# A change to a kernel

A Trainium2 kernel in raw Bass. Each change is traced through the code before it is run; then its result is given, and at the end why.

## The inputs

From the reference program:

~~~python
kernel_name = 'mk_decoder_preln_d1_seqx_r2_029c3d'
~~~

The reference program's inputs, by name, type and shape:

~~~text
x: float32 [4, 1024, 512]
ctx_1024: float32 [4, 1024, 512]
L0_attn_Wqkv: float32 [512, 1536]
L0_attn_bqkv: float32 [1536]
L0_attn_Wout: float32 [512, 512]
L0_attn_bout: float32 [512]
L0_xattn_wq: float32 [512, 512]
L0_xattn_bq: float32 [512]
L0_xattn_wk: float32 [512, 512]
L0_xattn_bk: float32 [512]
L0_xattn_wv: float32 [512, 512]
L0_xattn_bv: float32 [512]
L0_xattn_wo: float32 [512, 512]
L0_xattn_bo: float32 [512]
L0_xattn_pos_bias: float32 [1024, 1024]
L0_xattn_gamma: float32 [512]
L0_xattn_beta: float32 [512]
L0_xattn_w1: float32 [512, 2048]
L0_xattn_b1: float32 [2048]
L0_xattn_w2: float32 [2048, 512]
L0_xattn_b2: float32 [512]
L0_ffn_w1: float32 [2048, 512]
L0_ffn_conv_w: float32 [2048, 1, 3]
L0_ffn_conv_b: float32 [2048]
L0_ffn_w2: float32 [512, 2048]
~~~

## The kernel

This version passes the check below. Parts that the changes do not touch are left out, as marked.

~~~python
import math
from contextlib import ExitStack
import concourse.bass as bass
from concourse import mybir
F32 = mybir.dt.float32
F32R = mybir.dt.float32r
BF16 = mybir.dt.bfloat16
I32 = mybir.dt.int32
ALU = mybir.AluOpType
ACT = mybir.ActivationFunctionType
AX = mybir.AxisListType
P = 128
B, T, D = 4, 1024, 512
HEADS, DH = 16, 32
HID = 2048
N = B * T
KB = D // P
TB = T // P
HALF = 512
# ... lines 20 to 26 stand in the diff
        return ctx.enter_context(nc.psum_tensor(f"{stage}_{name}", shape, dt))
    semaphores = []
# ... lines 29 to 35 stand in the diff
    return sb, ps, sem
def past(engine, sem, value):
    if not (isinstance(value, int) and value <= 0):
        engine.wait_ge(sem, value)
def half_of(rows, n):
    return rows.rearrange("(n t p) d -> n p t d", p=P, t=HT)[bass.ds(n, 1)].rearrange("a p t d -> p (a t) d")
def tile_of(rows, i):
    return rows.rearrange("(n p) d -> n p d", p=P)[bass.ds(i, 1)].rearrange("a p d -> p (a d)")
# ... lines 44 to 61 left out
    for _ in range(4):
# ... lines 63 to 67 left out
def project_qkv(nc, x, Wqkv, bqkv, ffn_w1, ffn_w2, qk_parts, v_rows, w1T_parts, w2T_parts, w_mean):
# ... lines 69 to 79 left out
    with ExitStack() as ctx:
        sb, ps, sem = memory(nc, ctx, "qkv")
# ... lines 82 to 90 left out
        w_raw = sb("w_raw", [P, KB, W3])
        w_hi = sb("w_hi", [P, KB, W3], F32R)
        w_lo = sb("w_lo", [P, KB, W3], F32R)
# ... lines 94 to 97 left out
        x_in = sb("x_in", [P, 2, HT, D])
# ... lines 99 to 123 left out
        w_loaded = [sem(f"w_loaded{c}") for c in range(KB)]
        bias_loaded = sem("bias_loaded")
        bias_ready = sem("bias_ready")
        w_hi_ready = sem("w_hi_ready")
        w_lo_ready = [sem(f"w_lo_ready{c}") for c in range(KB)]
        ident_step = sem("ident_step")
        x_loaded = [sem(f"x_loaded{h}") for h in range(2)]
# ... lines 131 to 150 left out
        with nc.Block() as block:
            @block.sync
            def _(sp):
                sp.dma_start(x_in[:, 0], x_half[0]).then_inc(x_loaded[0], 16)
                for c in range(KB):
                    sp.dma_start(w_raw[:, c], w_rows[:, c]).then_inc(w_loaded[c], 16)
                sp.dma_start(x_in[:, 1], x_half[1]).then_inc(x_loaded[1], 16)
                def pair(b, last):
                    for h in range(2):
                        n = b * 2 + h
                        if not last:
                            sp.wait_ge(norm_ready, (n + 1) * HT)
                            sp.dma_start(x_in[:, h], x_half[bass.ds(n + 2, 1)].rearrange("a p t d -> p (a t) d"))\
                              .then_inc(x_loaded[h], 16)
# ... lines 165 to 183 left out
            def _(pool):
# ... lines 185 to 189 left out
                for c in (1, 3):
                    pool.wait_ge(w_hi_ready, c + 1)
                    pool.tensor_tensor(w_lo[:, c], w_raw[:, c], w_hi[:, c].bitcast(F32), ALU.subtract).then_inc(w_lo_ready[c], 1)
# ... lines 193 to 234 left out
            def _(pe):
# ... lines 236 to 259 left out
                def products(n, h, weights):
                    for f in range(PER_HALF):
# ... lines 262 to 267 left out
                        for c in range(KB):
                            if f == 0:
                                pe.wait_ge(w_lo_ready[c], 1)
# ... lines 271 to 295 left out
            def _(act):
# ... lines 297 to 335 left out
                def round_w(c):
                    act.wait_ge(w_loaded[c], 16)
                    act.copy(w_hi[:, c], w_raw[:, c]).then_inc(w_hi_ready, 1)
# ... lines 339 to 349 left out
            def _(dve):
                dve.sem_inc(acc_read, ACC)
                dve.sem_inc(xlo_ready, 2)
                def normalise(n, h):
                    s0 = n * STEPS
                    for t in range(HT):
                        dve.bn_stats(stats[:, h, t], x_in[:, h, t]).then_inc(stat_step, 1)
# ... lines 357 to 362 left out
                    for t in range(HT):
                        dve.tensor_scalar(normed[:, h, t], x_in[:, h, t], moments[:, h, t, 0:1],
                                          rstd[:, h, t:t + 1], ALU.subtract, ALU.mult).then_inc(norm_ready, 1)
                def split_x(n, h):
                    for c in range(KB):
# ... lines 368 to 370 left out
                        dve.tensor_tensor(xT_lo[:, h, c], turned[:, c % 2], xT_hi[:, h, c].bitcast(F32),
                                          ALU.subtract).then_inc(xlo_ready, 1)
# ... lines 373 to 398 left out
                def pair(b, last, weights):
                    for h in range(2):
# ... lines 401 to 404 left out
                        for f in range(PER_HALF):
# ... lines 406 to 410 left out
                            if f == (LATE if late else 1) and not last:
                                dve.wait_ge(turned_ready, (n + 1) * KB)
                                dve.wait_ge(x_loaded[h], (b + 2) * 16)
                                normalise(n + 2, h)
                def split_w(c):
                    dve.wait_ge(w_hi_ready, c + 1)
                    dve.tensor_tensor(w_lo[:, c], w_raw[:, c], w_hi[:, c].bitcast(F32), ALU.subtract).then_inc(w_lo_ready[c], 1)
                dve.wait_ge(x_loaded[0], 16)
# ... lines 419 to 424 left out
                dve.wait_ge(x_loaded[1], 16)
                normalise(1, 1)
                pair(0, False, False)
                mean_weights()
# ... lines 429 to 435 stand in the diff
    G = T // QG
    NG = HEADS // GH
    SLOPE = 2.0 ** -(2.0 ** -(math.log2(HEADS) - 3))
    PER_GROUP = GH * JT
    UNITS = G * PER_GROUP
# ... lines 441 to 445 left out
    with ExitStack() as ctx:
        sb, ps, sem = memory(nc, ctx, "attend")
# ... lines 448 to 487 left out
        rdenT_ready = sem("rdenT_ready")
        out_ready = sem("out_ready")
# ... lines 490 to 495 stand in the diff
        o_dram = o_parts.rearrange("b g p s t -> (b g) p s t")
        def split(i):
# ... lines 498 to 500 left out
        def exists(turn, group, back):
            return not (isinstance(turn, int) and turn * G + group < back)
# ... lines 503 to 507 left out
        def final(turn):
            return isinstance(turn, int) and turn == TURNS - 1
        with nc.Block() as block:
            @block.sync
            def _(sp):
                def body(turn):
                    first = isinstance(turn, int) and turn == 0
                    for h in range(GH):
                        if not first:
                            sp.wait_ge(scores_ready, turn * UNITS - PER_GROUP + JT * (h + 1))
                        rows = slice(h * DH, (h + 1) * DH)
                        for stack, dram, order in ((k_stack, k_dram, (0, 0, 1)), (q_stack, q_dram, (0, 1, 0))):
                            for r, s in enumerate(order):
                                sp.dma_start(stack[r * DH:(r + 1) * DH, h].bitcast(F32),
                                             dram[bass.ds(turn, 1), rows, s].rearrange("a p t -> p (a t)"))\
                                  .then_inc(qk_loaded[h], 16)
                    for c in range(TB):
                        if not first:
# ... lines 526 to 534 stand in the diff
                identity(pool, ident[:, :], ident_step)
                pool.wait_ge(setup_step, HEADS)
                for b in range(1, B):
# ... lines 538 to 540 left out
                def tables(turn):
                    first = isinstance(turn, int) and turn == 0
                    if not first:
# ... lines 544 to 547 left out
                    for h in range(GH):
                        if not first:
# ... lines 550 to 553 left out
                                           ALU.mult).then_inc(table_ready, 1)
                def low_part(turn, qg):
                    group = turn * G + qg - 2
# ... lines 557 to 564 stand in the diff
                turns(pool, body)
                low_part(TURNS, 0)
                low_part(TURNS, 1)
            @block.tensor
            def _(pe):
                pe.wait_ge(ident_step, 2)
                def score(turn, i):
# ... lines 572 to 575 left out
                    if not (isinstance(u, int) and u < 2):
                        pe.wait_ge(probs_ready, u - 1)
                    queries = slice(qg * QG + j * P, qg * QG + (j + 1) * P)
                    for k in range(T // HALF):
                        last = pe.matmul(scores[:, i % 2, k * HALF:(k + 1) * HALF], q_stack[:, h, queries],
                                         k_stack[:, h, k * HALF:(k + 1) * HALF], start=True, stop=True)
                    last.then_inc(scores_ready, 1)
                def turn_probs(turn, i):
                    u = turn * UNITS + i
                    pe.wait_ge(probs_ready, u + 1)
                    for x in range(2):
                        if not (isinstance(u, int) and u == 0):
# ... lines 588 to 592 left out
                def times_v(turn, qg, c):
# ... lines 594 to 601 left out
                    for h in range(GH):
                        rows = slice(h * DH, (h + 1) * DH)
# ... lines 604 to 634 left out
            def _(act):
                def exp(turn, i):
# ... lines 637 to 641 left out
                    if i % PER_GROUP == 0 and exists(turn, qg, 2):
                        act.wait_ge(rden_ready, turn * G + qg - 1)
                    act.activation(probs[:, i % 2], scores[:, i % 2], ACT.Exp, bias=neg_max[:, i % 4:i % 4 + 1],
                                   scale=-1.0, accum_out=den[:, qg % 2, j, h:h + 1]).then_inc(probs_ready, 1)
                def copy(turn, i, x):
                    qg, h, j = split(i)
                    act.wait_ge(turned_ready[x], turn * UNITS + i + 1)
                    if i % PER_GROUP == 0 and exists(turn, qg, 2):
                        act.wait_ge(pv_step, (turn * G + qg - 1) * TB)
                    act.copy(probsT[:, qg % 2, x * HB:(x + 1) * HB, h, j * P:(j + 1) * P], turned[:, x]).then_inc(copied[x], 1)
                def round_out(turn, qg):
                    group = turn * G + qg - 2
                    act.wait_ge(out_ready, group + 1)
                    if not (isinstance(group, int) and group == 0):
                        act.wait_ge(out_stored, group * 16)
                    act.copy(out_parts[:, 0], out_full[:, :]).then_inc(out_hi_ready, 1)
                def store_out(turn, qg):
# ... lines 659 to 661 left out
                    act.dma_start(o_dram[bass.ds(to, 1), :, :, tg * QG:(tg + 1) * QG].rearrange("a p s t -> p (a s) t"),
                                  out_parts[:, :, :].bitcast(F32)).then_inc(out_stored, 16)
                def copy_den(turn, qg):
                    act.wait_ge(den_turned_ready, turn * G + qg)
# ... lines 666 to 691 left out
                act.wait_ge(out_stored, TURNS * G * 16)
            @block.vector
            def _(dve):
# ... lines 695 to 707 left out
                def copy(turn, i):
                    qg, h, j = split(i)
                    dve.wait_ge(turned_ready[1], turn * UNITS + i + 1)
                    if i % PER_GROUP == 0 and exists(turn, qg, 2):
                        dve.wait_ge(pv_step, (turn * G + qg - 1) * TB)
                    dve.tensor_copy(probsT[:, qg % 2, HB:TB, h, j * P:(j + 1) * P], turned[:, 1]).then_inc(copied[1], 1)
                def before(turn, i):
                    qg, k = i // PER_GROUP, i % PER_GROUP
                    if k == 0 and exists(turn, qg, 2):
                        group = turn * G + qg - 2
                        dve.wait_ge(rdenT_ready, group + 1)
                        if not (isinstance(group, int) and group == 0):
# ... lines 720 to 722 left out
                    if k == 1 and exists(turn, qg, 1):
                        group = turn * G + qg - 1
                        dve.wait_ge(probs_ready, (group + 1) * PER_GROUP)
                        if not (isinstance(group, int) and group == 0):
# ... lines 727 to 731 left out
                def body(turn):
                    for i in range(UNITS):
                        if not (final(turn) and i + 1 >= UNITS):
                            maximum(*shifted(turn, i, 1))
                        if not (isinstance(turn, int) and turn == 0 and i == 0):
# ... lines 737 to 739 left out
                        before(turn, i)
                maximum(0, 0)
                turns(dve, body)
# ... lines 743 to 749 stand in the diff
    GROUP = 32
    STACK = 3 * GROUP
    assert NH == TB
# ... lines 753 to 769 stand in the diff
        emb_bo = sb("emb_bo", [P, 2, D])
        stats = sb("stats", [P, HT, 6])
        moments = sb("moments", [P, HT, 2])
# ... lines 773 to 775 left out
        eT_hi = sb("eT_hi", [P, KB, HALF], F32R)
        eT_lo = sb("eT_lo", [P, KB, HALF], F32R)
# ... lines 778 to 787 left out
        w_raw = kT[:, :, :].rearrange("p (i a) (b n) -> p i (a b) n", i=2, n=D)
# ... lines 789 to 792 left out
        turned = ps("turned", [P, 2, HALF])
        acc = ps("acc", [P, HT, HALF])
        band_turned = ps("band_turned", [P, HALF])
        w_loaded = [sem(f"w_loaded{i}") for i in range(2)]
        biases_loaded = sem("biases_loaded")
        w_hi_ready, w_lo_ready = sem("w_hi_ready"), sem("w_lo_ready")
        ident_step = sem("ident_step")
        o_loaded, x_loaded, ctx_loaded = sem("o_loaded"), sem("x_loaded"), sem("ctx_loaded")
        x_biased = sem("x_biased")
        out_ready, k_ready, v_ready, q_ready = (sem(f"{m}_ready") for m in NAMES)
        out_read, k_read, v_read, q_read = (sem(f"{m}_read") for m in NAMES)
# ... lines 804 to 840 left out
        with nc.Block() as block:
            @block.sync
            def _(sp):
                def load(n, b, h):
                    past(sp, out_ready, n * HT)
                    for g in range(KB):
                        sp.dma_start(o_in[:, g].bitcast(F32), o_parts[bass.ds(b, 1), g, :, :, h * HALF:(h + 1) * HALF]
                                     .rearrange("a p s t -> p (a s) t")).then_inc(o_loaded, 16)
                    past(sp, out_read, n * HT)
                    sp.dma_start(x_in[:, :, :], half_of(x, n)).then_inc(x_loaded, 16)
                def load_ctx(n):
                    past(sp, emb_ready, n * HT)
                    sp.dma_start(ctx_in[:, :, :], half_of(ctx_rows, n)).then_inc(ctx_loaded, 16)
                def store(n):
                    sp.wait_ge(norm_ready, (n + 1) * HT)
                    sp.dma_start(half_of(x1_rows, n), x1[:, :, :]).then_inc(x1_stored, 16)
                    for t in range(HT):
                        sp.wait_ge(bo_added, n * HT + t + 1)
                        sp.dma_start(tile_of(emb_rows, n * HT + t), emb_bo[:, t % 2]).then_inc(emb_stored[t % 2], 16)
                def load_band(t):
                    past(sp, band_turned_ready, t - 1)
                    near, cols = near_columns(t)
                    sp.dma_start(band[:, t % 2, cols], pos_bias[t * P:(t + 1) * P, near[0] * P:(near[-1] + 1) * P])\
                      .then_inc(band_loaded[t % 2], 16)
                def store_band(t):
                    sp.wait_ge(ew_lo_ready, 2 * (t + 1))
# ... lines 867 to 878 stand in the diff
                load_ctx(1)
                def step(n, h, more, b):
                    if more == 2:
                        load(n + 2, b + 1, h)
# ... lines 883 to 890 left out
                    if h == 1:
                        for tile, cols, ready, stored in ((kT, ek_cols, ek_ready, ek_stored), (vT, ekv_cols, ekv_ready, ekv_stored)):
# ... lines 893 to 896 left out
                        sp.dma_start(sum_cols[bass.ds(b, 1)].rearrange("a i c p t -> p (a i c) t"),
# ... lines 898 to 901 left out
                sp.dma_start(e0_rows, e0_stack[:, :].bitcast(F32)).then_inc(e0_stored, 16)
# ... lines 903 to 913 left out
            def _(pool):
                for tile, vector in ((bias_out, bout), (bias_o, bo), (bias_q, bq)):
                    pool.dma_start(tile[:, :], row(vector, 0, D)).then_inc(biases_loaded, 16)
                with nc.allow_non_contiguous_dma(reason="small bias vectors"):
                    for tile, vector in ((bias_k, bk), (bias_v, bv)):
                        pool.dma_start(tile[:, :], columns(vector, 0, D)).then_inc(biases_loaded, 16)
# ... lines 920 to 926 stand in the diff
                    pool.wait_ge(ctx_loaded, (n + 1) * 16)
                    for t in range(HT):
                        i = n * HT + t
# ... lines 930 to 959 left out
            def _(pe):
# ... lines 961 to 965 left out
                def by_rows(hi, lo, m):
                    return [pair for c in range(KB) for pair in
                            ((hi(c), w_hi[m][:, c]), (hi(c), w_lo[m][:, c]), (lo(c), w_hi[m][:, c]))]
                def by_columns(hi, lo, m, cols):
# ... lines 970 to 976 stand in the diff
                        elif not (isinstance(n, int) and n == 0):
                            pe.wait_ge(q_read, (n - 2) * HT + t + 1)
                        toks = slice(t * P, (t + 1) * P)
                        product(acc[:, t], by_rows(lambda c: o_in[:, c, 0, toks], lambda c: o_in[:, c, 1, toks], "out"), out_ready)
# ... lines 981 to 987 left out
                def step(n, h, more, b):
                    if more:
                        out_products(n + 1)
                    hi, lo = lambda c: eT_hi[:, c], lambda c: eT_lo[:, c]
# ... lines 992 to 998 stand in the diff
                        else:
# ... lines 1000 to 1011 stand in the diff
                        product(acc[:, t], by_rows(lambda c: hi(c)[:, toks], lambda c: lo(c)[:, toks], "q"), q_ready)
                    turn_band(n)
                    if more:
                        turn(n + 1, (h + 1) % 2)
                def turn_band(t):
                    pe.wait_ge(far_ready, t + 1)
                    past(pe, ew_lo_ready, 2 * t)
                    for c in range(ADJ):
# ... lines 1020 to 1035 stand in the diff
                    for c in range(KB):
                        act.wait_ge(turned_ready, n * KB + c + 1)
                        act.copy(eT_hi[:, c], turned[:, c % 2]).then_inc(ehi_ready, 1)
                def step(n, h, more, b):
                    for tile, bias, ready, read, stored in ((kT, bias_k, k_ready, k_read, ek_stored),
# ... lines 1041 to 1045 left out
                        for f in range(KB):
                            act.wait_ge(ready, n * KB + f + 1)
                            act.activation(tile[:, f, h * HALF:(h + 1) * HALF], acc[:, f], ACT.Identity,
# ... lines 1049 to 1057 left out
                    for t in range(HT):
# ... lines 1059 to 1063 left out
                        act.dma_start(tile_of(expq_rows, i), expq[:, t % 2]).then_inc(expq_stored[t % 2], 16)
# ... lines 1065 to 1071 left out
                round_w(3, NAMES[3])
                steps(act, step)
            @block.vector
# ... lines 1075 to 1081 stand in the diff
                    s0 = n * STEPS
                    past(dve, x1_stored, n * 16)
                    for t in range(HT):
                        i = n * HT + t
                        dve.wait_ge(x_biased, i + 1)
                        dve.wait_ge(out_ready, i + 1)
                        dve.tensor_tensor(x1[:, t], acc[:, t], x_in[:, t], ALU.add).then_inc(out_read, 1)
                        dve.wait_ge(out_read, i + 1)
                        dve.bn_stats(stats[:, t], x1[:, t]).then_inc(stat_step, 1)
                    dve.wait_ge(stat_step, s0 + HT)
                    dve.sem_inc(wait_taken, 1)
                    for t in range(HT):
                        dve.bn_aggr(moments[:, t], stats[:, t]).then_inc(stat_step, 1)
                    dve.wait_ge(stat_step, s0 + 2 * HT)
                    rsqrt(dve, moments[:, :, 1], rstd[:, :], nt_half[:, :], nt_square[:, :], stat_step, s0 + 2 * HT)
                    past(dve, turned_ready, n * KB)
                    past(dve, bo_added, n * HT)
                    for t in range(HT):
                        dve.tensor_scalar(emb[:, t], x1[:, t], moments[:, t, 0:1], rstd[:, t:t + 1],
                                          ALU.subtract, ALU.mult).then_inc(norm_ready, 1)
# ... lines 1102 to 1108 left out
                def step(n, h, more, b):
# ... lines 1110 to 1136 left out
                    dve.tensor_tensor(ewT_lo[:, n % 2], band_turned[:, 0:ADJ * P], ewT_hi[:, n % 2].bitcast(F32), ALU.subtract)\
                        .then_inc(ew_lo_ready, 1)
                    part = e0_stack[GROUP:2 * GROUP, n * P:(n + 1) * P]
                    dve.tensor_tensor(part, band_turned[GROUP:2 * GROUP, ADJ * P:], part.bitcast(F32), ALU.subtract).then_inc(ew_lo_ready, 1)
                    if h == 1:
                        for f in range(KB):
                            dve.wait_ge(v_read, n * KB + f + 1)
                            dve.wait_ge(ek_ready, b * KB + f + 1)
                            dve.tensor_tensor(vT[:, f], vT[:, f], kT[:, f], ALU.mult).then_inc(ekv_ready, 1)
                        for f in range(KB):
# ... lines 1147 to 1155 stand in the diff
                steps(dve, step)
def mix_out(nc, ewT_parts, e0_rows, wo, gamma, beta, emb_rows, expq_rows, ek_cols, ekv_cols, sum_cols, a_rows):
    ADJ = 3
# ... lines 1159 to 1165 left out
    with ExitStack() as ctx:
        sb, ps, sem = memory(nc, ctx, "mix_out")
# ... lines 1168 to 1174 left out
        w_hi = sb("w_hi", [P, KB, D], F32R)
        w_lo = sb("w_lo", [P, KB, D], F32R)
# ... lines 1177 to 1190 left out
        w_raw = z[:, 0]
# ... lines 1192 to 1206 left out
        w_hi_ready, w_lo_ready = sem("w_hi_ready"), sem("w_lo_ready")
# ... lines 1208 to 1239 left out
        with nc.Block() as block:
            @block.sync
            def _(sp):
                def load_ew(t):
                    near = adjacent(t)
                    cols = slice((near[0] - t + 1) * P, (near[-1] - t + 2) * P)
                    for i, tile in enumerate((ewT_hi, ewT_lo)):
                        sp.dma_start(tile[:, t, cols].bitcast(F32), ewT_parts[t, :, i, cols]).then_inc(ew_loaded[t], 16)
# ... lines 1248 to 1252 left out
                def load_sums(b):
                    past(sp, sums_copied, b * 3)
                    sp.dma_start(sums_in[:, :, :, :].rearrange("p i c t -> p (i c) t"),
                                 sum_cols[bass.ds(b, 1)].rearrange("a i c p t -> p (a i c) t")).then_inc(sums_loaded, 16)
                def load_rows(b, t):
                    past(sp, read["den"], b * TB + t - 3)
                    sp.dma_start(expq_in[:, t % 4], tile_of(expq_rows, b * TB + t)).then_inc(expq_loaded[t % 4], 16)
                    past(sp, read["out"], b * TB + t - 3)
                    sp.dma_start(emb_in[:, t % 4], tile_of(emb_rows, b * TB + t)).then_inc(emb_loaded[t % 4], 16)
# ... lines 1262 to 1273 left out
                sp.dma_start(e0_stack[:, :].bitcast(F32), e0_rows).then_inc(e0_loaded, 16)
# ... lines 1275 to 1278 left out
                sp.dma_start(w_raw, wo.rearrange("(c p) n -> p c n", p=P)).then_inc(loaded, 16)
# ... lines 1280 to 1283 left out
            def _(pool):
# ... lines 1285 to 1296 left out
                def split_e(b, t, i):
# ... lines 1298 to 1300 left out
                    pool.tensor_tensor(e_lo[:, t, i], e_full[:, i], e_hi[:, t, i].bitcast(F32), ALU.subtract).then_inc(e_lo_ready, 1)
                def scale_and_shift(b, h, tiles):
# ... lines 1303 to 1309 left out
                    if HT - 1 in tiles:
                        pool.wait_ge(shifted, (n + 1) * HT)
                        pool.sem_inc(wait_taken, 1)
                        pool.dma_start(half_of(a_rows, n), z[:, h]).then_inc(stored[h], 16)
# ... lines 1314 to 1336 left out
                pool.dma_start(half_of(a_rows, 2 * B - 1), z[:, 1]).then_inc(stored[1], 16)
# ... lines 1338 to 1340 left out
            def _(pe):
# ... lines 1342 to 1390 left out
                def out_product(b, s):
                    t = s - LAG
                    pe.wait_ge(y_lo_ready, b * TB + t + 1)
                    if isinstance(t, int) and isinstance(b, int) and b == 0 and t == 0:
                        pe.wait_ge(w_lo_ready, 1)
# ... lines 1396 to 1425 left out
            def _(act):
# ... lines 1427 to 1442 left out
                def body(b, first, more):
                    for s in range(TB):
# ... lines 1445 to 1450 left out
                        if first and s == 0:
                            act.wait_ge(loaded, 16)
                            act.copy(w_hi[:, :, :], w_raw).then_inc(w_hi_ready, 1)
# ... lines 1454 to 1463 left out
            def _(dve):
                def split_sums(b):
                    for i in range(2):
                        dve.wait_ge(sums_hi, b * 2 + i + 1)
                        part = sums[2 * GROUP:STACK, i]
                        dve.tensor_tensor(part, sum_acc[2 * GROUP:STACK, i], part.bitcast(F32), ALU.subtract).then_inc(sums_split, 1)
                def split_y(b, t):
                    dve.wait_ge(y_hi_ready, b * TB + t + 1)
                    dve.tensor_tensor(yT_lo[:, t % 2], turned[:, 0], yT_hi[:, t % 2].bitcast(F32), ALU.subtract).then_inc(y_lo_ready, 1)
# ... lines 1473 to 1484 left out
                def residual(b, t):
# ... lines 1486 to 1496 left out
                    if k == HT - 1:
# ... lines 1498 to 1505 left out
                        else:
                            for j in range(HT):
                                dve.tensor_scalar(z[:, h, j], z[:, h, j], moments[:, j, 0:1], rstd[:, j:j + 1],
                                                  ALU.subtract, ALU.mult).then_inc(norm_ready, 1)
                def finish_last(h):
                    for j in range(HT):
                        dve.scalar_tensor_tensor(out=z[:, h, j], in0=z[:, h, j], scalar=moments[:, j, 0:1], in1=gamma_row[:, :],
                                                 op0=ALU.subtract, op1=ALU.mult).then_inc(last_scaled, 1)
# ... lines 1514 to 1517 left out
                def body(b, first, more):
                    for s in range(TB):
                        if not (first and s < LAG):
                            split_y(b, s - LAG)
                        if first and s == 1:
                            dve.wait_ge(w_hi_ready, 1)
                            dve.tensor_tensor(w_lo[:, :, :], w_raw, w_hi[:, :, :].bitcast(F32), ALU.subtract).then_inc(w_lo_ready, 1)
# ... lines 1525 to 1536 left out
def cross_ffn(nc, w1, b1, w2, b2, gamma, beta, a_rows, x1_rows, w_mean, x2_rows, xq_parts, x_units):
# ... lines 1538 to 1549 left out
    with ExitStack() as ctx:
        sb, ps, sem = memory(nc, ctx, "cross_ffn")
# ... lines 1552 to 1588 left out
        w_loaded = [sem(f"w_loaded{i}") for i in range(2)]
        rows_loaded = sem("rows_loaded")
        w_hi_ready, w_lo_ready = sem("w_hi_ready"), sem("w_lo_ready")
# ... lines 1592 to 1626 left out
        with nc.Block() as block:
            @block.sync
            def _(sp):
                def load_a(n, h):
                    past(sp, out_read, (n - 1) * HT)
                    sp.dma_start(a_in[:, h], half_of(a_rows, n)).then_inc(a_loaded[h], 16)
                load_a(0, 0)
                for k in range(CHUNKS):
                    past(sp, w_lo_ready, 2 * k - 1)
                    sp.dma_start(w1_raw[:, :, :], w1[:, k * W:(k + 1) * W].rearrange("(c p) n -> p c n", p=P))\
                        .then_inc(w_loaded[0], 16)
                    past(sp, w_lo_ready, 2 * k)
                    sp.dma_start(w2_raw[:, :, :], w2[k * W:(k + 1) * W, :].rearrange("(c p) n -> p c n", p=P))\
                        .then_inc(w_loaded[1], 16)
                def store(n):
                    sp.wait_ge(x2_ready, (n + 1) * HT)
                    sp.dma_start(half_of(x2_rows, n), z[:, :, :]).then_inc(stored, 16)
                def step(n, h, more, b):
                    if more:
                        load_a(n + 1, 1 - h)
                    if isinstance(n, int) and n == 0:
                        sp.wait_ge(w_lo_ready, 2 * CHUNKS)
# ... lines 1649 to 1670 left out
            def _(pool):
# ... lines 1672 to 1688 left out
            def _(pe):
# ... lines 1690 to 1710 left out
                def w2_product(n, j):
                    if isinstance(n, int) and n == 0 and j % (HB // CHUNKS) == 0:
                        pe.wait_ge(w_lo_ready, 2 * (j // (HB // CHUNKS)) + 2)
# ... lines 1714 to 1749 left out
            def _(act):
                def round_w(k):
                    for i, (hi, _, raw) in enumerate(chunk(k)):
                        act.wait_ge(w_loaded[i], (k + 1) * 16)
                        act.copy(hi, raw).then_inc(w_hi_ready, 1)
# ... lines 1755 to 1794 left out
            def _(dve):
                dve.sem_inc(alo_ready, 2)
                dve.wait_ge(rows_loaded, 4 * 16)
                def split_w(k):
                    for i, (hi, lo, raw) in enumerate(chunk(k)):
                        dve.wait_ge(w_hi_ready, 2 * k + i + 1)
                        dve.tensor_tensor(lo, raw, hi.bitcast(F32), ALU.subtract).then_inc(w_lo_ready, 1)
                def split_a(n):
                    for c in range(KB):
                        dve.wait_ge(ahi_ready, n * KB + c + 1)
                        dve.tensor_tensor(aT_lo[:, c], turned[:, c % 2], aT_hi[:, c].bitcast(F32), ALU.subtract).then_inc(alo_ready, 1)
# ... lines 1806 to 1812 left out
                def norm(n):
# ... lines 1814 to 1823 left out
                    for t in range(HT):
                        dve.scalar_tensor_tensor(out=z[:, t], in0=z[:, t], scalar=moments[:, t, 0:1], in1=gamma_row[:, :],
                                                 op0=ALU.subtract, op1=ALU.mult).then_inc(scaled, 1)
# ... lines 1827 to 1843 left out
                def quantise_x(n, t):
# ... lines 1845 to 1847 left out
                    dve.tensor_scalar(xn[:, :], z[:, t], x_moments[:, t, 0:1], x_rstd[:, t:t1], ALU.subtract, ALU.mult).then_inc(x_step, 1)
# ... lines 1849 to 1888 left out
def quantised_ffn(nc, w1T_parts, conv_w, conv_b, w2T_parts, w_mean, x2_rows, xq_parts, x_units, out_rows):
# ... lines 1890 to 1895 left out
    with ExitStack() as ctx:
        sb, ps, sem = memory(nc, ctx, "quantised_ffn")
# ... lines 1898 to 1925 left out
        w_loaded = [sem(f"w_loaded{i}") for i in range(2)]
# ... lines 1927 to 1957 left out
        with nc.Block() as block:
            @block.sync
            def _(sp):
# ... lines 1961 to 1969 left out
                sp.dma_start(w1T[:, :, :], w1T_parts.rearrange("k p n -> p k n")).then_inc(w_loaded[0], 16)
                sp.dma_start(w2T[:, :, :], w2T_parts.rearrange("f p n -> p f n")).then_inc(w_loaded[1], 16)
# ... lines 1972 to 1985 left out
            def _(pool):
# ... lines 1987 to 2017 left out
            def _(pe):
# ... lines 2019 to 2067 left out
                pe.wait_ge(w_loaded[0], 16)
                pe.wait_ge(w_loaded[1], 16)
                sequences(pe, body)
            @block.scalar
            def _(act):
# ... lines 2073 to 2112 left out
            def _(dve):
# ... lines 2114 to 2139 left out
                def dequantise(b, f):
# ... lines 2141 to 2144 left out
                    for s in range(2):
                        dve.wait_ge(h_ready, i * 2 + s + 1)
                        dve.tensor_tensor(y[:, f % 2, 1 + s * HALF:1 + (s + 1) * HALF], big[:, (f % 2) * 2 + s],
                                          unit_row[:, b % 2, s * HALF:(s + 1) * HALF], ALU.mult).then_inc(y_ready, 1)
# ... lines 2149 to 2178 left out
def decoder_layer(nc, x, ctx_1024, attn_Wqkv, attn_bqkv, attn_Wout, attn_bout, wq, bq, wk, bk, wv, bv, wo, bo, pos_bias,
# ... lines 2180 to 2182 left out
    def rows(tensor):
        return tensor.rearrange("b t d -> (b t) d")
    qk_parts = dram("qk_parts", [2, B, KB, P, 2, T])
    v_rows = dram("v_rows", [B, KB, T, P])
    o_parts = dram("o_parts", [B, KB, P, 2, T])
    x1_rows, emb_rows, expq_rows = (dram(name, [N, D]) for name in ("x1_rows", "emb_rows", "expq_rows"))
    ek_cols, ekv_cols = dram("ek_cols", [B, KB, P, T]), dram("ekv_cols", [B, KB, P, T])
    sum_cols = dram("sum_cols", [B, 2, KB, P, TB])
    a_rows, x2_rows = dram("a_rows", [N, D]), dram("x2_rows", [N, D])
    ewT_parts, e0_rows = dram("ewT_parts", [TB, P, 2, 3 * P]), dram("e0_rows", [96, T])
    xq_parts, x_units = dram("xq_parts", [N // P, P, D], BF16), dram("x_units", [N])
    w1T_parts, w2T_parts = dram("w1T_parts", [KB, P, HID], BF16), dram("w2T_parts", [HID // P, P, D], BF16)
# ... lines 2195 to 2203 stand in the diff
INPUTS = ["x", "ctx_1024", "L0_attn_Wqkv", "L0_attn_bqkv", "L0_attn_Wout", "L0_attn_bout",
          "L0_xattn_wq", "L0_xattn_bq", "L0_xattn_wk", "L0_xattn_bk", "L0_xattn_wv", "L0_xattn_bv",
          "L0_xattn_wo", "L0_xattn_bo", "L0_xattn_pos_bias", "L0_xattn_gamma", "L0_xattn_beta",
# ... lines 2207 to 2221 left out
~~~

## The check

Each version is built for the chip and then run in the instruction-level simulator with its race detector on. The run must end, and the outputs must be finite and agree with the reference within bounds. A version can fail by a data race, a semaphore race, a deadlock, NaN or inf, wrong values, a read of memory that it has not written, or a refusal by the build. The simulator fills memory that was never written with NaN and refuses most reads of bytes that still belong to an earlier tile.

## Change 1, to the kernel above

~~~diff
--- before.py
+++ after.py
@@ -20,7 +20,7 @@
 HT = HALF // P
 EPS = 1e-5
 RSQRT_SEED = float(0x5F3759DF)
-def memory(nc, ctx, stage):
+def memory(nc, ctx, stage, own=True):
     def sb(name, shape, dt=F32):
         return ctx.enter_context(nc.sbuf_tensor(f"{stage}_{name}", shape, dt))
     def ps(name, shape, dt=F32):
@@ -29,7 +29,8 @@
     def clear_semaphores():
         nc.clear_and_free_semaphores(semaphores)
         nc.all_engine_barrier()
-    ctx.callback(clear_semaphores)
+    if own:
+        ctx.callback(clear_semaphores)
     def sem(name):
         semaphores.append(nc.alloc_semaphore(f"{stage}_{name}"))
         return semaphores[-1]
@@ -429,7 +430,7 @@
                 for b in range(1, B - 1):
                     pair(b, False, True)
                 pair(B - 1, True, False)
-def attend(nc, qk_parts, v_rows, o_parts):
+def attend(nc, qk_parts, v_rows, o_parts, x, Wout, first):
     GH = P // DH
     QG = 2 * P
     JT = QG // P
@@ -490,6 +491,8 @@
         out_hi_ready = sem("out_hi_ready")
         out_lo_ready = sem("out_lo_ready")
         out_stored = sem("out_stored")
+        wout_loaded, wout_step = sem("wout_loaded"), sem("wout_step")
+        first_loaded = sem("first_loaded")
         q_dram = qk_parts[0].rearrange("b g p s t -> (b g) p s t")
         k_dram = qk_parts[1].rearrange("b g p s t -> (b g) p s t")
         v_dram = v_rows.rearrange("b g (c p) d -> (b g) p c d", p=P)
@@ -526,9 +529,18 @@
                             sp.wait_ge(pv_step, (turn * G - 1) * TB + c + 1)
                         sp.dma_start(v_in[:, c], v_dram[bass.ds(turn, 1), :, c].rearrange("a p d -> p (a d)"))\
                           .then_inc(v_loaded[c], 16)
+                def load_first():
+                    sp.wait_ge(wout_step, 2)
+                    sp.dma_start(first["x_in"][:, :, :], half_of(x, 0)).then_inc(first_loaded, 16)
+                    sp.wait_ge(out_stored, KB * G * 16)
+                    for g in range(KB):
+                        sp.dma_start(first["o_in"][:, g].bitcast(F32), o_parts[0, g, :, :, 0:HALF]).then_inc(first_loaded, 16)
                 turns(sp, body)
+                load_first()
+                sp.wait_ge(first_loaded, (KB + 1) * 16)
             @block.gpsimd
             def _(pool):
+                pool.dma_start(first["x_in"][:, :, :], Wout.rearrange("(c p) n -> p c n", p=P)).then_inc(wout_loaded, 16)
                 pool.iota(offsets[:, :], pattern=[[1, SPAN]], base=P - T, channel_multiplier=-1).then_inc(offsets_ready, 1)
                 for h in range(HEADS):
                     pool.memset(slopes[:, h // GH, h % GH:h % GH + 1], SLOPE ** h).then_inc(setup_step, 1)
@@ -557,8 +569,18 @@
                     pool.wait_ge(out_hi_ready, group + 1)
                     pool.tensor_tensor(out_parts[:, 1], out_full[:, :], out_parts[:, 0].bitcast(F32), ALU.subtract)\
                         .then_inc(out_lo_ready, 1)
+                def split_wout():
+                    raw = first["x_in"][:, :, :]
+                    pool.wait_ge(wout_loaded, 16)
+                    pool.tensor_copy(first["w_hi"][:, :, :], raw).then_inc(wout_step, 1)
+                    pool.wait_ge(wout_step, 1)
+                    pool.tensor_tensor(first["w_lo"][:, :, :], raw, first["w_hi"][:, :, :].bitcast(F32), ALU.subtract).then_inc(wout_step, 1)
                 def body(turn):
                     tables(turn)
+                    if isinstance(turn, int) and turn == 0:
+                        split_wout()
+                    if isinstance(turn, int) and turn == 0:
+                        split_wout()
                     for qg in range(G):
                         if exists(turn, qg, 2):
                             low_part(turn, qg)
@@ -743,7 +765,7 @@
                 for i in range(PER_GROUP):
                     before(TURNS, i)
                 before(TURNS, PER_GROUP)
-def mix_in(nc, x, ctx_rows, o_parts, Wout, bout, wq, bq, wk, bk, wv, bv, bo, x1_rows, emb_rows, expq_rows, ek_cols, ekv_cols, sum_cols, pos_bias, ewT_parts, e0_rows):
+def mix_in(nc, x, ctx_rows, o_parts, first_in, bout, wq, bq, wk, bk, wv, bv, bo, x1_rows, emb_rows, expq_rows, ek_cols, ekv_cols, sum_cols, pos_bias, ewT_parts, e0_rows):
     STEPS = 2 * HT + RSQRT_STEPS
     NH = 2 * B
     ADJ = 3
@@ -753,17 +775,17 @@
     with ExitStack() as ctx:
         sb, ps, sem = memory(nc, ctx, "mix_in")
         NAMES = ("out", "k", "v", "q")
-        SOURCES = dict(out=Wout, k=wk, v=wv, q=wq)
-        w_hi = {m: sb(f"w{m}_hi", [P, KB, D], F32R) for m in NAMES}
-        w_lo = {m: sb(f"w{m}_lo", [P, KB, D], F32R) for m in NAMES}
+        SOURCES = dict(k=wk, v=wv, q=wq)
+        w_hi = {m: sb(f"w{m}_hi", [P, KB, D], F32R) for m in NAMES[1:]}
+        w_lo = {m: sb(f"w{m}_lo", [P, KB, D], F32R) for m in NAMES[1:]}
+        w_hi["out"], w_lo["out"] = first_in["w_hi"], first_in["w_lo"]
+        o_in, x_in = first_in["o_in"], first_in["x_in"]
         bias_out = sb("bias_out", [P, D])
         bias_o = sb("bias_o", [P, D])
         bias_q = sb("bias_q", [P, D])
         bias_k = sb("bias_k", [P, KB])
         bias_v = sb("bias_v", [P, KB])
         ident = sb("ident", [P, P])
-        o_in = sb("o_in", [P, KB, 2, HALF], F32R)
-        x_in = sb("x_in", [P, HT, D])
         ctx_in = sb("ctx_in", [P, HT, D])
         x1 = sb("x1", [P, HT, D])
         emb = sb("emb", [P, HT, D])
@@ -867,12 +889,9 @@
                     for i, tile in enumerate((ewT_hi, ewT_lo)):
                         near, cols = near_columns(t)
                         sp.dma_start(ewT_parts[t, :, i, cols], tile[:, t % 2, cols].bitcast(F32)).then_inc(ew_stored[t % 2], 16)
-                sp.dma_start(w_raw[:, 0], SOURCES["out"].rearrange("(c p) n -> p c n", p=P)).then_inc(w_loaded[0], 16)
-                load(0, 0, 0)
-                sp.wait_ge(o_loaded, KB * 16)
                 load_ctx(0)
                 for i, m in enumerate(NAMES[1:], 1):
-                    past(sp, w_lo_ready, i - 1)
+                    past(sp, w_lo_ready, i - 2)
                     sp.dma_start(w_raw[:, i % 2], SOURCES[m].rearrange("(c p) n -> p c n", p=P)).then_inc(w_loaded[i % 2], 16)
                 load(1, 0, 1)
                 store(0)
@@ -920,7 +939,7 @@
                 identity(pool, ident[:, :], ident_step)
                 pool.wait_ge(biases_loaded, 5 * 16)
                 def bias_x(n):
-                    pool.wait_ge(x_loaded, (n + 1) * 16)
+                    past(pool, x_loaded, n * 16)
                     for t in range(HT):
                         pool.tensor_tensor(x_in[:, t], x_in[:, t], bias_out[:, :], ALU.add).then_inc(x_biased, 1)
                 def embed(n):
@@ -970,7 +989,7 @@
                     return [pair for c in range(KB) for pair in
                             ((w_hi[m][:, c, cols], hi(c)), (w_lo[m][:, c, cols], hi(c)), (w_hi[m][:, c, cols], lo(c)))]
                 def out_products(n):
-                    pe.wait_ge(o_loaded, (n + 1) * KB * 16)
+                    past(pe, o_loaded, n * KB * 16)
                     for t in range(HT):
                         if isinstance(n, int) and n == 1:
                             pe.wait_ge(out_read, t + 1)
@@ -992,7 +1011,7 @@
                     pe.wait_ge(elo_ready, 2 + (n + 1) * KB)
                     first = isinstance(n, int) and n == 0
                     if first:
-                        pe.wait_ge(w_lo_ready, NAMES.index("k") + 1)
+                        pe.wait_ge(w_lo_ready, NAMES.index("k"))
                     for f in range(KB):
                         if more:
                             pe.wait_ge(out_read, (n + 1) * HT + f + 1)
@@ -1000,12 +1019,12 @@
                             pe.wait_ge(q_read, (n - 1) * HT + f + 1)
                         product(acc[:, f], by_columns(hi, lo, "k", slice(f * P, (f + 1) * P)), k_ready)
                     if first:
-                        pe.wait_ge(w_lo_ready, NAMES.index("v") + 1)
+                        pe.wait_ge(w_lo_ready, NAMES.index("v"))
                     for f in range(KB):
                         pe.wait_ge(k_read, n * KB + f + 1)
                         product(acc[:, f], by_columns(hi, lo, "v", slice(f * P, (f + 1) * P)), v_ready)
                     if first:
-                        pe.wait_ge(w_lo_ready, NAMES.index("q") + 1)
+                        pe.wait_ge(w_lo_ready, NAMES.index("q"))
                     for t in range(HT):
                         toks = slice(t * P, (t + 1) * P)
                         pe.wait_ge(v_read, n * KB + t + 1)
@@ -1020,16 +1039,15 @@
                         cols = slice(c * P, (c + 1) * P)
                         pe.transpose(band_turned[:, cols], band[:, t % 2, cols], ident[:, :])
                     pe.transpose(band_turned[0:STACK, ADJ * P:], e0_far[:, :], ident[:, :]).then_inc(band_turned_ready, 1)
-                pe.wait_ge(w_lo_ready, 1)
                 out_products(0)
                 turn(0, 0)
                 steps(pe, step)
             @block.scalar
             def _(act):
                 def round_w(i, m):
-                    act.wait_ge(w_loaded[i % 2], (i // 2 + 1) * 16)
+                    act.wait_ge(w_loaded[i % 2], (i + 1) // 2 * 16)
                     act.copy(w_hi[m][:, :, :], w_raw[:, i % 2]).then_inc(w_hi_ready, 1)
-                for i in range(3):
+                for i in range(1, 3):
                     round_w(i, NAMES[i])
                 act.wait_ge(biases_loaded, 5 * 16)
                 def round_emb(n, h):
@@ -1075,7 +1093,7 @@
             def _(dve):
                 dve.sem_inc(elo_ready, 2)
                 def split_w(i, m):
-                    dve.wait_ge(w_hi_ready, i + 1)
+                    dve.wait_ge(w_hi_ready, i)
                     dve.tensor_tensor(w_lo[m][:, :, :], w_raw[:, i % 2], w_hi[m][:, :, :].bitcast(F32), ALU.subtract)\
                         .then_inc(w_lo_ready, 1)
                 def residual_norm(n):
@@ -1147,9 +1165,8 @@
                             dve.wait_ge(ekv_ready, b * KB + f + 1)
                             sum_tiles(1, f, vT)
                 dve.wait_ge(biases_loaded, 5 * 16)
-                split_w(0, "out")
+                residual_norm(0)
                 split_w(1, "k")
-                residual_norm(0)
                 split_w(2, "v")
                 split_emb(0, 0)
                 split_w(3, "q")
@@ -2195,9 +2212,13 @@
     with ExitStack() as ctx:
         w_mean = ctx.enter_context(nc.sbuf_tensor("w_mean", [P, 2], F32))[:, :]
         project_qkv(nc, x, attn_Wqkv, attn_bqkv, w1, w2, qk_parts, v_rows, w1T_parts, w2T_parts, w_mean)
-        attend(nc, qk_parts, v_rows, o_parts)
-        mix_in(nc, rows(x), rows(ctx_1024), o_parts, attn_Wout, attn_bout, wq, bq, wk, bk, wv, bv, bo,
-               x1_rows, emb_rows, expq_rows, ek_cols, ekv_cols, sum_cols, pos_bias, ewT_parts, e0_rows)
+        with ExitStack() as carried:
+            sb, _, _ = memory(nc, carried, "carried", own=False)
+            first = dict(w_hi=sb("wout_hi", [P, KB, D], F32R), w_lo=sb("wout_lo", [P, KB, D], F32R),
+                         o_in=sb("o_in", [P, KB, 2, HALF], F32R), x_in=sb("x_in", [P, HT, D]))
+            attend(nc, qk_parts, v_rows, o_parts, rows(x), attn_Wout, first)
+            mix_in(nc, rows(x), rows(ctx_1024), o_parts, first, attn_bout, wq, bq, wk, bk, wv, bv, bo,
+                   x1_rows, emb_rows, expq_rows, ek_cols, ekv_cols, sum_cols, pos_bias, ewT_parts, e0_rows)
         mix_out(nc, ewT_parts, e0_rows, wo, gamma, beta, emb_rows, expq_rows, ek_cols, ekv_cols, sum_cols, a_rows)
         cross_ffn(nc, xw1, xb1, xw2, xb2, gamma, beta, a_rows, x1_rows, w_mean, x2_rows, xq_parts, x_units)
         quantised_ffn(nc, w1T_parts, conv_w, conv_b, w2T_parts, w_mean, x2_rows, xq_parts, x_units, rows(out))
~~~

### Trace

1. The diff, hunk by hunk.
 - `memory` gains `own`; with `own=False` no clear callback is registered.
 - `attend` takes `x, Wout, first`, and adds semaphores `wout_loaded`, `wout_step`, `first_loaded`.
 - SP in `attend` gains `load_first`, which writes `first["x_in"]` and `first["o_in"]`.
 - Pool gains a DMA of `Wout` into `first["x_in"]`, the function `split_wout`, and two identical guarded calls of it in `body`.
 - `mix_in` takes `first_in`; `o_in`, `x_in`, `w_hi["out"]`, `w_lo["out"]` come from it.
 - SP in `mix_in` loses the Wout load, `load(0, 0, 0)` and its wait; `past` becomes `i - 2`.
 - `bias_x` waits `n * 16`; `out_products` waits `n * KB * 16`.
 - PE's `w_lo_ready` waits drop by one, and the wait for 1 goes.
 - ACT's `round_w` starts at 1 with count `(i + 1) // 2 * 16`; DVE's `split_w` waits `i`; `residual_norm(0)` moves ahead of `split_w(1)`.
 - `decoder_layer` allocates the four carried tensors around both stages.

2. Carried memory. Bytes per partition: `wout_hi` 4*512*4 = 8192, `wout_lo` 8192, `o_in` 4*2*512*4 = 16384, `x_in` 4*512*4 = 8192, so 40960 in all. `mix_in` loses the same amount, so its total is unchanged. `attend` grows by 40960, and its own tensor list is left out, so no total can be formed. The carried tensors live until both stages end. With `own=False` no semaphores are created there, so nothing is left uncleared.

3. The renumbered weight semaphores in `mix_in`.
 - i=1: `w_loaded[1]`, count (2//2)*16 = 16, the first load of slot 1.
 - i=2: `w_loaded[0]`, 3//2 = 1, so 16, the first load of slot 0.
 - i=3: `w_loaded[1]`, 4//2 = 2, so 32, the second load of slot 1.
 - The load of i=3 waits `w_lo_ready` >= 1, which is the split of "k", the previous reader of slot 1. i=1 and i=2 give -1 and 0, no wait.
 - `split_w(1)` waits `w_hi_ready` 1, and so on to 3. PE waits for k, v, q are 1, 2, 3.
 All agree.

4. The activations of half 0. `bias_x(0)` and `out_products(0)` have no wait now. Who writes the bytes? `load_first` does: 1 + 4 DMAs on `first_loaded`, and SP waits `(KB + 1) * 16` = 80, the full count, before its block ends. `clear_semaphores` at the stage's exit also calls `nc.all_engine_barrier()`. For n=1, `bias_x` waits 16 and `out_products` waits 64, the counts of `load(1, 0, 1)` alone. The SP load for n=1 waits `out_ready` 4 and `out_read` 4, so half 0 is consumed first. Closed.

5. Does moving `residual_norm(0)` earlier create a cycle? It waits on `x_biased` and `out_ready`, from Pool and PE. PE's `out_products(0)` needs only carried tensors. It does not need `w_lo_ready`. No cycle.

6. `load_first` reading `o_parts`: batch 0 is KB groups, each G stores, and `sp.wait_ge(out_stored, KB * G * 16)`. `round_out` waits `out_stored` at `group * 16` before refilling `out_parts`, so the stores are taken one after another and the count means the first 16 stores have landed. Shapes: destination `o_in[:, g]` is [128, 2, 512], source `o_parts[0, g, :, :, 0:512]` is the same. Closed.

7. `split_wout`, first call. The DMA brings `wout_loaded` to 16. `tensor_copy` writes `w_hi`, step 1. `wait_ge(wout_step, 1)` orders the subtraction's read of `w_hi` behind that write. The subtraction writes `w_lo`, step 2. All operands are SBUF, legal for Pool. SP's wait for 2 matches exactly one call.

8. The second call. The guard `isinstance(turn, int) and turn == 0` is printed twice, so a turn that runs it once runs it twice. `wout_loaded` is already 16, so it does not hold. The second `tensor_copy` writes `w_hi` again, step 3, with nothing between it and the first subtraction, which reads `w_hi`. Then `pool.wait_ge(wout_step, 1)` runs: is it a wait for the second copy? The count is already at least 1 from the first copy, so it does not hold. The second subtraction then reads `w_hi` with no effective wait on the second copy, and writes `w_lo`, step 4.

9. Does Pool's queue order close that pair? The Trainium skill's GPSIMD page says that completion of an instruction does not hold back the next Pool instruction, and that each core starts N+1 when its own share is done. Here each core reads its own partitions, so stale data on the chip is less likely than in a cross-core read. The check, however, asks for ordering: `split_wout` itself puts a wait between copy and subtraction, and DVE code such as `dve.wait_ge(out_read, i + 1)` ahead of `bn_stats` waits on its own engine's result. The second pair lacks that wait in effect.

10. The other side of the same duplicate: SP waits `wout_step` >= 2 before writing `x_in` with x. After two steps, the second copy and second subtraction may still read `raw`, which is `x_in`. The full total is 4. Is another line holding SP back? `load_first` follows `turns(sp, body)`, whose last trip waits on `scores_ready`, which depends on tables from later Pool instructions. That likely holds SP back until the second call is done, though it does not wait on steps 3 and 4 themselves. SP's wait for 2 alone orders the DMA write after the first call only.

11. Values: the second call rewrites the same bytes if `raw` is still Wout, so a wrong number is not expected in the simulator. `wout_step` is incremented only by Pool, and waits are >=, so a semaphore complaint is possible if the increments 2 and 3 count as unordered, but less direct than the memory pair.

12. Weighing. Arithmetic, counts and carried lifetimes agree. The fault is the repeated `split_wout()`: the second subtraction reads `w_hi` behind a wait already met by the first call, and SP's wait for 2 by itself leaves the second reads of `x_in` uncovered. The unordered pair on `w_hi` is present on every schedule. The forecast is a data race; the leading alternative is that the detector accepts Pool's queue order and the version passes.

Verdict before the run: it fails with a data race (chance of passing: 17 in 100).

### Result

The version failed with a data race.

~~~text
RaceCondition: Single-core race (core 0)
WRITE(carried_wout_hi) without proper synchronization with prior op READ(carried_wout_hi) which is Pool instruction #132, but this WRITE is only synchronized with Pool instructions through #131.
Prior Instruction I-3605 :  PL TensorTensor wait:S[attend_wout_step]>=1 out=[dt.float32r@carried_wout_lo_set:[[2048, 128], [1, 2048]]] in=[dt.float32@carried_x_in_set:[[2048, 128], [1, 2048]], dt.float32@carried_wout_hi_set:[[2048, 128], [1, 2048]]] op=AluOpType.subtract  update:S[attend_wout_step]++1
Current Instruction I-3607 :  PL TensorCopy wait:S[attend_wout_loaded]>=16 out=[dt.float32r@carried_wout_hi_set:[[2048, 128], [1, 2048]]] in=[dt.float32@carried_x_in_set:[[2048, 128], [1, 2048]]]  update:S[attend_wout_step]++1
~~~

## Trying a fix

Step 8 found the repeated `split_wout()`. The message gives its first pair: I-3607, the second call's `tensor_copy`, writes `carried_wout_hi` while I-3605, the first call's subtraction and Pool instruction #132, reads it; the wait on `attend_wout_loaded` for 16 covers Pool only through #131. Dropping one call also makes SP's wait for 2 complete.

~~~diff
--- before.py
+++ after.py
@@ -578,6 +578,4 @@
                 def body(turn):
                     tables(turn)
-                    if isinstance(turn, int) and turn == 0:
-                        split_wout()
                     if isinstance(turn, int) and turn == 0:
                         split_wout()
~~~

With one call, `wout_step` ends at 2: the copy is step 1, the subtraction waits for it and is step 2, and SP's wait for 2 covers both readers of `x_in` before x overwrites it. No other wait counts on steps 3 or 4. The remaining risk is a second fault that the early stop hid, in the handover to `mix_in` or in the SBUF total; the build reached the run, so space is unlikely. Chance of passing: 88 in 100.

The patched version passed the check.

The run confirms that one `split_wout()` call passes; the patched version was not run on a chip. The patch cures the fault and gives up none of the change. "covers Pool only through #131" credits the wrong wait: `wout_loaded` counts only the Wout DMA, issued before either copy. The first subtraction's wait on `wout_step` for 1, met by the first copy, supplies that cover.

## Why change 1 failed

The deciding rule comes from the message: for the check, Pool's queue order alone does not order a write behind an earlier read of the same bytes. A wait whose count was met before that read adds nothing. Before the change, `mix_in` split the Wout weights once: ACT's `round_w(0, ...)` wrote the high part and DVE's `split_w(0, "out")` read it behind `w_hi_ready`, with no second write.

For the named pair only the checker objects. The Trainium skill's GPSIMD page says each core starts the next Pool instruction after finishing its share of the last; both instructions cover 128 partitions from the same start, so each core overwrites only what it has finished reading. The copy also rewrites equal bytes while `x_in` holds Wout. Not run on a chip.

The trace in hindsight. Step 8 decided it: the repeated guard, and the second copy writing `w_hi` "with nothing between it and the first subtraction", which is the pair in the message. Steps 8 and 12 then put the weight on the second subtraction, a later pair that the message never reached.

Recounted, the 40960 bytes of step 2, the 80 on `first_loaded` of step 4 and the total of 4 on `wout_step` of step 10 hold.

Whether the chain in step 10 covers the reads of `x_in` that step 12 calls "uncovered" rests on left-out lines between the tables and `scores_ready`; the result does not settle it. The patched version lacks that doubt, since `wout_step` ends at 2. Step 11's semaphore complaint was a guess and was not what stopped the run. The result settles step 12's doubt about queue order.

To carry over. When a change makes a block with fixed semaphore thresholds run twice, check each write of the second pass against the first pass's last reader, because a threshold already met in the first pass adds no ordering when the second pass waits on it again.
